# A change to a kernel

A Trainium2 kernel in raw Bass. Each change is traced through the code before it is run; then its result is given, and at the end why.

## The inputs

The reference program's inputs, by name, type and shape:

~~~text
x: float32 [8, 128, 256]
ctx_2048: float32 [8, 128, 256]
L0_xattn_theta_w: float32 [64, 128]
L0_xattn_theta_b: float32 [64]
L0_xattn_phi_w: float32 [64, 128]
L0_xattn_phi_b: float32 [64]
L0_xattn_g_w: float32 [64, 128]
L0_xattn_g_b: float32 [64]
L0_xattn_ln_gamma: float32 [64, 256]
L0_xattn_ln_beta: float32 [64, 256]
L0_xattn_out_w: float32 [128, 64]
L0_xattn_out_b: float32 [128]
L0_ffn_conv_w: float32 [256, 2]
L0_ffn_Wq: float32 [256, 128]
L0_ffn_Wk: float32 [256, 128]
L0_ffn_Wv: float32 [256, 256]
L0_ffn_Wg: float32 [256, 256]
L0_ffn_router_w: float32 [16, 16, 2]
L0_ffn_Wout: float32 [256, 256]
L1_xattn_gamma: float32 []
L1_ffn_router_w: float32 [256, 64]
L1_ffn_router_bias: float32 [64]
L1_ffn_wg: float32 [64, 256, 64]
L1_ffn_wu: float32 [64, 256, 64]
L1_ffn_wd: float32 [64, 64, 256]
L1_ffn_swg: float32 [2, 256, 256]
L1_ffn_swu: float32 [2, 256, 256]
L1_ffn_swd: float32 [2, 256, 256]
~~~

## The kernel

This version passes the check below. Parts that the changes do not touch are left out, as marked.

~~~python
import numpy as np
import concourse.bass as bass
from concourse import mybir
from contextlib import ExitStack
F32 = mybir.dt.float32
BF16 = mybir.dt.bfloat16
ALU = mybir.AluOpType
ACT = mybir.ActivationFunctionType
X_AXIS = mybir.AxisListType.X
P = 128
# ... lines 11 to 16 stand in the diff
class Shared:
    pass
def stage_a(nc, shared, x, ctx_in, theta_wT, phi_wT, g_wT, out_wT2, col_consts, gamma2, beta2):
    stack = ExitStack()
    with stack:
        def sb(name, shape, dt=F32):
            return stack.enter_context(nc.sbuf_tensor(name, shape, dt))
        sem = shared.sem
        NP = NB // 2
        X, C, ident, half = shared.X, shared.C, shared.ident, shared.half
# ... lines 27 to 30 left out
        cols = sb("cols", [P, 4])
        gamma = sb("gamma", [P, T])
# ... lines 33 to 35 left out
        mv = sb("mv", [P, NB, 2])
        vare = sb("vare", [P, NB])
        rstd = sb("rstd", [P, NB])
        xn = sb("xn", [P, 2, 2, T])
# ... lines 40 to 46 left out
        pT = sb("pT", [P, 4, T])
# ... lines 48 to 52 left out
        trs = sb("trs", [P, 1])
        h1 = sb("h1", [P, T])
        h2 = sb("h2", [P, T])
# ... lines 56 to 61 stand in the diff
        s_mv = sem("mv_ready")
        s_rstd = sem("rstd_ready")
        s_xn = sem("xn_ready")
# ... lines 65 to 70 left out
        s_ex = sem("exp_done")
# ... lines 72 to 83 left out
        s_h3 = sem("h3_ready")
        s_h = sem("h_ready")
        s_o = sem("o_done")
# ... lines 87 to 98 stand in the diff
            pool.memset(blk64[:, :], 0.0).then_inc(s_id, 1)
            pool.memset(half[:, :], -0.5).then_inc(s_id, 1)
            pool.wait_ge(s_id, 3)
            pool.affine_select(out=ident[:, :], in_=ident[:, :], compare_op=ALU.not_equal, fill=1.0, base=0,
# ... lines 103 to 105 left out
            pool.wait_ge(s_id, 5)
            pool.memset(blk64[64:128, 64:128], 1.0 / 64).then_inc(s_id, 1)
            pool.wait_ge(s_id, 6)
# ... lines 109 to 114 stand in the diff
                pool.tensor_tensor(h2[:, :], h1[:, :], gamma[:, :], ALU.mult).then_inc(s_h2, 1)
                pool.wait_ge(s_h2, i + 1)
                pool.tensor_tensor(h3[:, :], h2[:, :], beta[:, :], ALU.add).then_inc(s_h3, 1)
                pool.wait_ge(s_xa, i + 1)
                pool.wait_ge(sc_, 16)
                pool.tensor_tensor(X[:, 2 * i:2 * i + 2, :], xa[:, :, :], C[:, 2 * i:2 * i + 2, :], ALU.add).then_inc(s_x1, 1)
        @block.scalar
        def _(act):
            act.dma_start(cols[:, :], col_consts).then_inc(sw, 16)
            act.dma_start(thw[:, :], theta_wT).then_inc(sw, 16)
            act.dma_start(phw[:, :], phi_wT).then_inc(sw, 16)
            act.dma_start(gw[:, :], g_wT).then_inc(sw, 16)
            act.dma_start(C[:, :, :], ctx_in.rearrange("b p t -> p b t")).then_inc(sc_, 16)
            act.dma_start(outw[:, :, :], out_wT2).then_inc(sw, 16)
            act.dma_start(gamma[:, :], gamma2).then_inc(sw, 16)
            act.dma_start(beta[:, :], beta2).then_inc(sw, 16)
            act.wait_ge(sw, 7 * 16)
            def front(i):
# ... lines 133 to 140 left out
                last.then_inc(s_ex, 1)
            def back(i):
                act.wait_ge(s_pt, i + 1)
                nc.scalar.copy(pT[:, 0:2, :], PS[4][:, :]).then_inc(s_pta, 1)
# ... lines 145 to 156 left out
        def _(dve):
            n = [0]
            def link(ins):
                n[0] += 1
                ins.then_inc(s_dv, 1)
                dve.wait_ge(s_dv, n[0])
# ... lines 163 to 169 left out
            nc.vector.tensor_scalar(vare[:, :], mv[:, :, 1], EPS, None, ALU.add).then_inc(s_mv, 1)
            dve.wait_ge(s_rstd, 1)
            def xnorm(i):
# ... lines 173 to 178 left out
                last.then_inc(s_xn, 1)
# ... lines 180 to 190 left out
            def norm(i):
                s = i % 2
                dve.wait_ge(s_ex, i + 1)
                link(nc.vector.reciprocal(prec[:, s, :], psums[:, s, :]))
                if i:
                    dve.wait_ge(s_pt, i)
                for k in range(4):
                    last = nc.vector.tensor_scalar(pn[:, k, :], pr[:, s, k, :], prec[:, s, k:k + 1], None, ALU.mult)
                last.then_inc(s_pn, 1)
            def back(i):
# ... lines 201 to 220 left out
                nc.vector.scalar_tensor_tensor(xa[:, :, :], PS[7][:, :].rearrange("p (b t) -> p b t", b=2), outb,
                                               X[:, 2 * i:2 * i + 2, :], ALU.add, ALU.add).then_inc(s_xa, 1)
# ... lines 223 to 231 left out
        def _(pe):
            pe.wait_ge(sw, 7 * 16)
            pe.wait_ge(sc_, 16)
            pe.wait_ge(s_id, 6)
            def front(i):
# ... lines 237 to 241 left out
                pe.wait_ge(s_xn, i + 1)
# ... lines 243 to 253 left out
                if i:
                    pe.wait_ge(s_ex, i)
# ... lines 256 to 289 left out
            for i in range(NP + 1):
                if i < NP:
# ... lines 292 to 294 left out
def stage_b(nc, shared, conv_cols, w_qg, w_kv, rw, rot, w_out):
    stack = ExitStack()
    with stack:
        def sb(name, shape, dt=F32):
            return stack.enter_context(nc.sbuf_tensor(name, shape, dt))
        sem = shared.sem
        X, ident, half = shared.X, shared.ident, shared.half
# ... lines 302 to 308 stand in the diff
        wb = sb("b_wb", [P, 2, 384])
        wo = sb("b_wo", [P, 2, T])
        rws = sb("b_rw", [P, H, DV, 2])
# ... lines 312 to 317 left out
        mv = sb("b_mv", [P, L, 2])
        vare = sb("b_vare", [P, L])
        rstd = sb("b_rstd", [P, L])
        xn = sb("b_xn", [P, 2, 2, T])
# ... lines 322 to 327 left out
        D = sb("b_D", [P, L, H])
# ... lines 329 to 347 left out
        S = sb("b_S", [P, 2, L * H])
# ... lines 349 to 351 left out
        sq = sb("b_sq", [P, 4, T])
        vs = sb("b_vs", [P, 4 * H])
        ve = sb("b_ve", [P, 4 * H])
# ... lines 355 to 361 stand in the diff
        s_wd = sem("b_weights_ready")
        s_mv, s_rstd = sem("b_mv"), sem("b_rstd")
        s_xn, s_t, s_xt, s_y, s_xc, s_p = sem("b_xn"), sem("b_transposed"), sem("b_xT_sb"), sem("b_conv"), sem("b_xc"), sem("b_proj")
        s_qgd, s_kv = sem("b_qgd_sb"), sem("b_kv_sb")
        s_qr, s_kr = sem("b_q_rot"), sem("b_k_rot")
        s_abs, s_sg = sem("b_abs"), sem("b_sig")
        s_pr, s_s2, s_W, s_O = sem("b_prod"), sem("b_scores"), sem("b_W"), sem("b_O")
        s_red = sem("b_prod_used")
        s_sq, s_ve, s_vr, s_og, s_on, s_ot, s_ots, s_y2, s_x2 = (sem("b_" + n) for n in
            ("sq", "ve", "vr", "og", "on", "oT", "oT_sb", "wout", "x2"))
        s_dv, s_pl = sem("b_dve_chain"), sem("b_pool_chain")
        block = stack.enter_context(nc.Block())
        @block.sync
        def _(sp):
            sp.dma_start(cw[:, :, :], conv_cols).then_inc(s_cw, 16)
            sp.dma_start(wa[:, :, 0:384], w_qg.rearrange("(c p) n -> p c n", p=P)).then_inc(s_w, 16)
            sp.dma_start(wb[:, :, :], w_kv.rearrange("(c p) n -> p c n", p=P)).then_inc(s_w, 16)
# ... lines 379 to 384 stand in the diff
                sp.dma_start(rows[P * per * j:P * per * (j + 1), :].rearrange("(p t) d -> p t d", p=P), zeros[:, :].unsqueeze(1).broadcast_to([P, per, T])).then_inc(shared.s_zeroed, 16)
        @block.gpsimd
        def _(pool):
            n = [0]
            def link(ins):
# ... lines 390 to 395 stand in the diff
                link(pool.memset(lp1[:, l, :], float(l + 1)))
            link(pool.memset(XT[:, :, 0, :], 0.0))
            pool.memset(half[:, :], -0.5).then_inc(s_lp, 1)
            pool.wait_ge(s_lp, 1)
            pool.wait_ge(s_mv, 1)
            pool.tensor_tensor(rstd[:, :], vare[:, :], half[:, 0:L], ALU.pow).then_inc(s_rstd, 1)
            pool.wait_ge(s_tg, 16)
            def rot_k(g):
                pool.wait_ge(s_kv, 4 * (g + 1))
                ls = slice(4 * g, 4 * g + 4)
                k = KV[:, ls, 0:P]
                cos = trig[:, 0, ls, :].unsqueeze(2).broadcast_to([P, 4, 2 * H, 4])
                sin = trig[:, 1, ls, :].unsqueeze(2).broadcast_to([P, 4, H, 4])
# ... lines 409 to 414 left out
                pool.tensor_tensor(KR[:, ls, :], r1k[:, :, :], r2k[:, :, :], ALU.add).then_inc(s_kr, 1)
                pool.wait_ge(s_kr, g + 1)
            def prod_qk(l):
# ... lines 418 to 420 left out
                pool.tensor_tensor(prod[:, l % 2, 0:(l + 1) * P].rearrange("p (m x) -> p m x", m=l + 1),
                                   QR[:, l, :].unsqueeze(1).broadcast_to([P, l + 1, P]), KR[:, 0:l + 1, :], ALU.mult).then_inc(s_pr, 1)
            def gate(g):
                pool.wait_ge(s_ve, g + 1)
                pool.tensor_tensor(vr[:, :], ve[:, :], half[:, 0:4 * H], ALU.pow).then_inc(s_vr, 1)
# ... lines 426 to 438 left out
        def _(act):
            for g in range(NG + 1):
# ... lines 441 to 449 left out
                if g > 0:
                    for l in (2 * g - 2, 2 * g - 1):
                        act.wait_ge(s_p, l + 1)
                        bank = PS[2 + 2 * (l % 2)]
                        nc.scalar.activation(Q[:, l, :], bank[:, 0:P], ACT.Silu)
                        nc.scalar.activation(G[:, l, :], bank[:, P:P + T], ACT.Silu)
                        nc.scalar.copy(D[:, l, :], bank[:, 384:400]).then_inc(s_qgd, 1)
            act.wait_ge(s_abs, 1)
            nc.scalar.activation(sg[:, :, :], absd[:, :, :], ACT.Sigmoid).then_inc(s_sg, 1)
            for g in range(2):
# ... lines 460 to 463 left out
                for j in range(4):
# ... lines 465 to 468 left out
                    nc.scalar.copy(oT[:, l % 2, 0:T], PS[l % 2][:, 0:T]).then_inc(s_ots, 1)
        @block.vector
        def _(dve):
            n = [0]
            def link(ins):
                n[0] += 1
                ins.then_inc(s_dv, 1)
                dve.wait_ge(s_dv, n[0])
# ... lines 477 to 498 left out
            def norm(g):
                if g >= 2:
                    dve.wait_ge(s_t, g - 1)
                for j in range(2):
                    l = 2 * g + j
                    last = nc.vector.tensor_scalar(xn[:, g % 2, j, :], X[:, l, :], mv[:, l, 0:1], rstd[:, l:l + 1], ALU.subtract, ALU.mult)
                last.then_inc(s_xn, 1)
# ... lines 506 to 559 left out
            def attend(l):
# ... lines 561 to 569 left out
                nc.vector.reduce_sum(O[:, l, :], W[:, s, 0:m * T].rearrange("p (m x) -> p x m", m=m), X_AXIS).then_inc(s_O, 1)
            def head_norm(g):
# ... lines 572 to 575 left out
                nc.vector.tensor_scalar(ve[:, :], vs[:, :], 1.0 / DV, EPS, ALU.mult, ALU.add).then_inc(s_ve, 1)
            def scale(g):
                dve.wait_ge(s_vr, g + 1)
                dve.wait_ge(s_og, g + 1)
                nc.vector.tensor_tensor(on[:, g, :, :].rearrange("p l (h d) -> p (l h) d", h=H), og[:, :, :].rearrange("p l (h d) -> p (l h) d", h=H),
                                        vr[:, :].unsqueeze(2).broadcast_to([P, 4 * H, DV]), ALU.mult).then_inc(s_on, 1)
            def residual(l):
                dve.wait_ge(s_y2, l + 1)
                nc.vector.tensor_tensor(X[:, l, :], PS[2 + l % 2][:, 0:T], X[:, l, :], ALU.add).then_inc(s_x2, 1)
# ... lines 585 to 599 left out
        def _(pe):
            def transposes(g):
                pe.wait_ge(s_xn, g + 1)
# ... lines 603 to 628 left out
            for l in range(L):
# ... lines 630 to 638 left out
                for c in range(2):
                    last = nc.tensor.matmul(PS[2 + l % 2][:, 0:T], oT[:, l % 2, c * P:(c + 1) * P], wo[:, c, :], start=(c == 0), stop=(c == 1))
                last.then_inc(s_y2, 1)
def stage_c(nc, shared, gamma):
    stack = ExitStack()
    with stack:
        def sb(name, shape, dt=F32):
            return stack.enter_context(nc.sbuf_tensor(name, shape, dt))
        sem = shared.sem
# ... lines 648 to 725 stand in the diff
            def link(ins):
                n[0] += 1
# ... lines 728 to 786 stand in the diff
            def link(ins):
                n[0] += 1
                ins.then_inc(s_dv, 1)
                dve.wait_ge(s_dv, n[0])
            for b in range(NB):
                last = nc.vector.bn_stats(stats[:, b, :], X[:, b, :])
            link(last)
            for b in range(NB):
                last = nc.vector.bn_aggr(mv[:, b, :], stats[:, b, :])
# ... lines 796 to 828 stand in the diff
                for a in range(2):
# ... lines 830 to 846 stand in the diff
            for b in range(NB):
                if b >= 2:
                    pe.wait_ge(s_vz, b - 1)
                for c in range(NC):
# ... lines 851 to 914 stand in the diff
        NG = E // 4
# ... lines 916 to 921 stand in the diff
        iota = sb("d_iota", [P, E])
        iotai = sb("d_iotai", [P, E], I32)
        base_a = sb("d_base_a", [P, E])
# ... lines 925 to 931 left out
        mv = sb("d_mv", [P, NB, 2])
        vare = sb("d_vare", [P, NB])
        rstd = sb("d_rstd", [P, NB])
# ... lines 935 to 970 left out
        wgo = sgs[:, 0, :].rearrange("p (c t f) -> p c t f", c=2, f=F)
        wuo = sgs[:, 1, :].rearrange("p (c t f) -> p c t f", c=2, f=F)
        YD = shared.YD
        PS = [stack.enter_context(nc.psum_tensor(f"d_ps{i}", [P, 512], F32)) for i in range(8)]
        PGATE, PUP, PY, PX = PS[0:2], PS[2:4], PS[4:6], PS[6:8]
        def sems(*names):
            return [sem("d_" + n) for n in names]
        s_w, s_wd, s_const, s_mv, s_rstd, s_xn = sems("w_in", "wd_in", "consts", "mv", "rstd", "xn")
        s_t, s_xt, s_r, s_mask, s_rank, s_slot = sems("xT_done", "xT_sb", "router", "mask", "rank", "slots")
        s_lgm, s_ex, s_wt, s_eid, s_sc = sems("lg_minus_max", "exp", "weights", "overflow_experts", "scattered")
        s_sgu, s_ssg, s_sh, s_sy, s_shx = sems("sh_gate_up", "sh_silu", "sh_hidden", "sh_down", "sh_added")
        s_xg = sems("xg_in0", "xg_in1", "xg_in2")
        s_xo, s_px, s_xea, s_xed, s_gu = sems("overflow_in", "xg_transposed", "xgT_act", "xgT_dve", "gate_up")
# ... lines 984 to 989 stand in the diff
        wg_v = w_gate.rearrange("(c p) n -> p c n", p=P)
        wu_v = w_up.rearrange("(c p) n -> p c n", p=P)
        block = stack.enter_context(nc.Block())
        @block.sync
        def _(sp):
            sp.dma_start(wr[:, :, :], w_router.rearrange("(c p) n -> p c n", p=P)).then_inc(s_w, 16)
            sp.dma_start(bias[:, :], router_bias.partition_broadcast(P)).then_inc(s_w, 16)
            sp.dma_start(WD[:, E * F // P:, :], w_down[E * F:, :].rearrange("(c p) n -> p c n", p=P)).then_inc(s_w, 16)
            for q in range(4):
                n = E * F // P // 4
                sp.dma_start(WD[:, n * q:n * (q + 1), :], w_down[P * n * q:P * n * (q + 1), :].rearrange("(c p) n -> p c n", p=P)).then_inc(s_wd, 16)
            sp.wait_ge(s_sc, 16 * NPAIR)
            for g in range(NG):
                if g >= 3:
                    sp.wait_ge(s_px, g - 2)
                sp.dma_start(xg[:, g % 3, :, :], XG[512 * g:512 * (g + 1), :].rearrange("(t p) d -> p t d", p=P)).then_inc(s_xg[g % 3], 16)
            sp.wait_ge(s_eid, 1)
            def load_overflow(i, results_left=None):
                sp.dma_start(xgo[:, :, :], XG[bass.ds(ROW0 + i * 512, 512), :].rearrange("(t p) d -> p t d", p=P)).then_inc(s_xo, 16)
                for j in range(4):
                    e = sp.value_load(eidi[0:1, bass.ds(i * 4 + j, 1)], min_val=0, max_val=E - 1)
                    sp.dma_start(wgo[:, :, j, :], wg_v[:, :, bass.ds(e * F, F)]).then_inc(s_xo, 16)
                    if j == 3 and results_left is not None:
                        sp.wait_ge(s_yso, results_left)
                    sp.dma_start(wuo[:, :, j, :], wu_v[:, :, bass.ds(e * F, F)]).then_inc(s_xo, 16)
                    sp.dma_start(wdo[64 * (j % 2):64 * (j % 2) + 64, j // 2, :], w_down[bass.ds(e * F, F), :]).then_inc(s_xo, 16)
# ... lines 1016 to 1021 left out
            for b in range(NB):
                sp.wait_ge(s_x4, b + 1)
                sp.dma_start(out[b], X[:, b, :]).then_inc(s_out, 16)
            sp.wait_ge(s_out, 16 * NB)
        @block.gpsimd
        def _(pool):
            n = [0]
            def link(ins):
                n[0] += 1
                ins.then_inc(s_pl, 1)
                pool.wait_ge(s_pl, n[0])
# ... lines 1033 to 1042 left out
            pool.wait_ge(s_mv, 1)
            pool.tensor_tensor(rstd[:, :], vare[:, :], half[:, 0:NB], ALU.pow).then_inc(s_rstd, 1)
            pool.wait_ge(shared.s_zeroed, 16 * shared.n_zero_dmas)
            pool.wait_ge(s_xn, NB)
# ... lines 1047 to 1065 left out
            for i in range(NPAIR):
                b, k = i // K, i % K
                if k == 0 and b >= 2:
                    pool.wait_ge(s_x4, b - 1)
                if i == 0:
                    pool.wait_ge(s_px, NG)
                pool.indirect_dma_start(out=xg[:, b % 2, k, :], out_offset=None, in_=YD[:, :],
# ... lines 1073 to 1078 stand in the diff
            act.wait_ge(s_lgm, 1)
            nc.scalar.activation(lb[:, :, :], lb[:, :, :], ACT.Exp).then_inc(s_ex, 1)
            for n in range(2 * NSH):
# ... lines 1082 to 1085 left out
            for g in range(NG + 1):
                if g < NG:
# ... lines 1088 to 1090 left out
                    nc.scalar.copy(xgT[:, g % 2, 0, :, :], PX[0][:, :].rearrange("p (t n) -> p t n", t=4)).then_inc(s_xea, 1)
# ... lines 1092 to 1096 left out
                if g:
# ... lines 1098 to 1101 left out
                    nc.scalar.copy(ysb[:, m % 2, 0:4:2, :], PY[0][:, :].rearrange("p (t n) -> p t n", t=2)).then_inc(s_ya, 1)
            act.wait_ge(s_eid, 1)
            n_over = act.value_load(eidi[0:1, OVER_TILES:OVER_TILES + 1], min_val=0, max_val=OVER_TILES - 1)
            with act.Fori(0, NOG) as i:
                with act.If(i * 4 < n_over):
                    act.wait_ge(s_px, i + (NG + 1))
                    nc.scalar.copy(xgT[:, 0, 0, :, :], PX[0][:, :].rearrange("p (t n) -> p t n", t=4)).then_inc(s_xea, 1)
# ... lines 1109 to 1111 left out
                    nc.scalar.copy(yso[:, 0:4:2, :], PY[0][:, :].rearrange("p (t n) -> p t n", t=2)).then_inc(s_ya, 1)
        @block.vector
        def _(dve):
            n = [0]
            def link(ins):
                n[0] += 1
                ins.then_inc(s_dv, 1)
                dve.wait_ge(s_dv, n[0])
# ... lines 1120 to 1125 left out
            nc.vector.tensor_scalar(vare[:, :], mv[:, :, 1], EPS, None, ALU.add).then_inc(s_mv, 1)
            dve.wait_ge(s_rstd, 1)
            for b in range(NB):
                nc.vector.tensor_scalar(XN[:, b, :], X[:, b, :], mv[:, b, 0:1], rstd[:, b:b + 1], ALU.subtract, ALU.mult).then_inc(s_xn, 1)
# ... lines 1130 to 1143 left out
            with nc.allow_low_precision(reason="counts of 0 and 1"):
                nc.vector.reduce_sum(mask[:, :, :], oh[:, :, :, :].rearrange("p b k e -> p b e k"), X_AXIS).then_inc(s_mask, 1)
            link(nc.vector.tensor_reduce(nmx[:, :], lg[:, :, :], X_AXIS, ALU.max, negate=True))
            nc.vector.tensor_tensor(lb[:, :, :], lg[:, :, :], nmx[:, :].unsqueeze(2).broadcast_to([P, NB, E]), ALU.add).then_inc(s_lgm, 1)
# ... lines 1148 to 1162 left out
            for q in range(2):
                bs = slice(4 * q, 4 * q + 4)
# ... lines 1165 to 1190 left out
            nc.vector.tensor_tensor(wt[:, :, :], wk[:, :, :], rden[:, :].unsqueeze(2).broadcast_to([P, NB, K]), ALU.mult).then_inc(s_wt, 1)
# ... lines 1192 to 1231 left out
        def _(pe):
            for b in range(NB):
                pe.wait_ge(s_xn, b + 1)
                if b >= 2:
                    pe.wait_ge(s_xt, b - 1)
                bank = PX[0] if b % 2 == 0 else PY[1]
# ... lines 1238 to 1250 left out
            def shared_gate_up(n):
# ... lines 1252 to 1254 left out
                for bank, w in ((PGATE, WG), (PUP, WU)):
                    for c in range(2):
                        last = nc.tensor.matmul(bank[n % 2][:, :], w[:, c, E * F + P * fc:E * F + P * (fc + 1)],
                                                XT[:, c, 4 * tg:4 * tg + 4, :], start=(c == 0), stop=(c == 1))
                last.then_inc(s_sgu, 1)
            def shared_down(m):
# ... lines 1261 to 1263 left out
                for j in range(2):
                    b = 2 * m + j
                    for fc in range(NSH):
# ... lines 1267 to 1273 stand in the diff
            nc.tensor.matmul(PX[1][:, :], tril[:, :], mask[:, :, :], start=True, stop=False)
            for b in range(NB - 1):
                nc.tensor.matmul(PX[1][:, E * (b + 1):], ones[:, :], mask[:, b, :].unsqueeze(1).broadcast_to([P, NB - 1 - b, E]), start=False, stop=(b == NB - 2))
# ... lines 1277 to 1292 left out
            def gate_up(slot, wg, wu):
                for bank, w in ((PGATE[slot], wg), (PUP[slot], wu)):
                    for j in range(2):
                        for c in range(2):
                            for s in range(2):
                                last = nc.tensor.matmul(bank[64 * s:64 * s + 64, j * P:(j + 1) * P], w(c, 2 * j + s), xgT[:, slot, c, 2 * j + s, :],
# ... lines 1299 to 1305 left out
            def first_half(g):
                pe.wait_ge(s_xg[g % 3], 16 * (g // 3 + 1))
                if g:
                    pe.wait_ge(s_xea, g)
# ... lines 1310 to 1315 stand in the diff
                pe.wait_ge(s_xea, g + 1)
                pe.wait_ge(s_xed, g + 1)
                if g >= 2:
                    pe.wait_ge(s_h, g - 1)
                gate_up(g % 2, lambda c, t: WG[:, c, F * (4 * g + t):F * (4 * g + t + 1)], lambda c, t: WU[:, c, F * (4 * g + t):F * (4 * g + t + 1)])
# ... lines 1321 to 1345 left out
def build(nc, x, ctx_in, theta_wT, phi_wT, g_wT, out_wT2, col_consts, gamma2, beta2,
          conv_cols, w_qg, w_kv, rw, rot, w_out, gamma,
          w_router, router_bias, w_gate, w_up, w_down, out):
    stack = ExitStack()
    with stack:
        shared = Shared()
        shared.sem = lambda name: stack.enter_context(nc.semaphore(name))
        shared.X = stack.enter_context(nc.sbuf_tensor("X", [P, NB, T], F32))
        shared.C = stack.enter_context(nc.sbuf_tensor("C", [P, NB, T], F32))
        shared.ident = stack.enter_context(nc.sbuf_tensor("ident", [P, P], F32))
# ... lines 1356 to 1369 stand in the diff
    from concourse import mybir as _mybir
    from concourse.bass_utils import run_bass_kernel_spmd as _run
    a = {k: np.asarray(v) for k, v in inputs.items()}
    two = lambda m: np.ascontiguousarray(np.concatenate([m, m], axis=0))
    def own_half(w):
        z = np.zeros_like(w)
        return np.stack([np.concatenate([w, z]), np.concatenate([z, w])], axis=1)
    host = {
        "x": a["x"], "ctx_in": a["ctx_2048"],
        "theta_wT": a["L0_xattn_theta_w"].T, "phi_wT": a["L0_xattn_phi_w"].T, "g_wT": a["L0_xattn_g_w"].T,
        "out_wT2": own_half(a["L0_xattn_out_w"].T),
        "col_consts": np.stack([two(a["L0_xattn_theta_b"]), two(a["L0_xattn_phi_b"]), two(a["L0_xattn_g_b"]), a["L0_xattn_out_b"]], axis=1),
        "gamma2": two(a["L0_xattn_ln_gamma"]), "beta2": two(a["L0_xattn_ln_beta"]),
# ... lines 1383 to 1409 left out
~~~

## The check

Each version is built for the chip and then run in the instruction-level simulator with its race detector on. The run must end, and the outputs must be finite and agree with the reference within bounds. A version can fail by a data race, a semaphore race, a deadlock, NaN or inf, wrong values, a read of memory that it has not written, or a refusal by the build. The simulator fills memory that was never written with NaN and refuses most reads of bytes that still belong to an earlier tile.

## Change 1, to the kernel above

~~~diff
--- before.py
+++ after.py
@@ -11,6 +11,8 @@
 NB = 8
 T = 256
 EPS = 1e-5
+QPART = (0, 1, 2, 0, 1, 0)
+KPART = (0, 0, 0, 1, 1, 2)
 N_EXPERT = 64
 OVER_TILES = 32
 N_TILES = N_EXPERT + OVER_TILES
@@ -56,6 +58,7 @@
         h3 = sb("h3", [P, T])
         hr = sb("hr", [P, T])
         xa = sb("xa", [P, 2, T])
+        ksp, kr = shared.ksp, sb("kr", [P, 2, T])
         PS = [stack.enter_context(nc.psum_tensor(f"ps{i}", [P, 512], F32)) for i in range(8)]
         sx, sc_, sw = sem("x_in"), sem("ctx_in"), sem("w_in")
         s_id = sem("ident_ready")
@@ -87,12 +90,16 @@
         s_xa = sem("xa_ready")
         s_x1 = sem("x1_ready")
         s_dv = sem("dve_chain")
+        s_ks, s_kr = sem("ctx_split"), sem("ctx_rest")
         thb, phb, gb, outb = (cols[:, j:j + 1] for j in range(4))
         block = stack.enter_context(nc.Block())
         @block.sync
         def _(sp):
             sp.dma_start(X[:, 0:2, :], x[0:2].rearrange("b p t -> p b t")).then_inc(sx, 16)
             sp.dma_start(X[:, 2:NB, :], x[2:NB].rearrange("b p t -> p b t")).then_inc(sx, 16)
+            sp.wait_ge(s_ks, 3 * NP)
+            for h in range(8):
+                sp.dma_start(shared.kd[:, :, :, h, :].rearrange("d j b t -> d (j b) t"), ksp[16 * h:16 * h + 16, :, :, :].rearrange("p j b t -> p (j b) t")).then_inc(shared.s_kd, 16)
         @block.gpsimd
         def _(pool):
             pool.memset(ident[:, :], 0.0).then_inc(s_id, 1)
@@ -109,6 +116,16 @@
             pool.wait_ge(s_mv, 1)
             pool.tensor_tensor(rstd[:, :], vare[:, :], half[:, 0:NB], ALU.pow).then_inc(s_rstd, 1)
             for i in range(NP):
+                bs = slice(2 * i, 2 * i + 2)
+                pool.wait_ge(sc_, 16)
+                pool.tensor_copy(ksp[:, 0, bs, :], C[:, bs, :]).then_inc(s_ks, 1)
+                pool.wait_ge(s_ks, 3 * i + 1)
+                pool.tensor_tensor(kr[:, :, :], C[:, bs, :], ksp[:, 0, bs, :], ALU.subtract).then_inc(s_kr, 1)
+                pool.wait_ge(s_kr, i + 1)
+                pool.tensor_copy(ksp[:, 1, bs, :], kr[:, :, :]).then_inc(s_ks, 1)
+                pool.wait_ge(s_ks, 3 * i + 2)
+                pool.tensor_tensor(ksp[:, 2, bs, :], kr[:, :, :], ksp[:, 1, bs, :], ALU.subtract).then_inc(s_ks, 1)
+                pool.wait_ge(s_ks, 3 * i + 3)
                 pool.wait_ge(s_tv, i + 1)
                 pool.tensor_tensor(trs[:, :], tm[:, 3:4], half[:, 0:1], ALU.pow).then_inc(s_tr, 1)
                 pool.wait_ge(s_h1, i + 1)
@@ -302,7 +319,8 @@
         L, H, DK, DV = NB, 16, 8, 16
         NG = L // 2
         zeros = sb("b_zeros", [P, T])
-        s_z = sem("b_zeros_ready")
+        one3 = sb("b_one3", [3, 8 * T], BF16)
+        s_z, s_one3 = sem("b_zeros_ready"), sem("b_ones_ready")
         shared.n_zero_dmas = 8
         cw = sb("b_cw", [P, 2, 2])
         wa = sb("b_wa", [P, 2, 400])
@@ -355,7 +373,7 @@
         vr = sb("b_vr", [P, 4 * H])
         og = sb("b_og", [P, 4, T])
         on = sb("b_on", [P, 2, 4, T])
-        oT = sb("b_oT", [P, 2, 2 * T])
+        oT = xn[:, :, :, :].rearrange("p a j t -> p a (j t)")
         PS = [stack.enter_context(nc.psum_tensor(f"b_ps{i}", [P, 512], F32)) for i in range(8)]
         s_w, s_cw, s_rw, s_wo, s_tg = sem("b_w_in"), sem("b_cw_in"), sem("b_rw_in"), sem("b_wo_in"), sem("b_trig_in")
         s_lp = sem("b_consts")
@@ -379,6 +397,11 @@
             sp.dma_start(rws[:, :, :, :], rw.partition_broadcast(P)).then_inc(s_rw, 16)
             sp.dma_start(trig[:, :, :, :], rot.partition_broadcast(P)).then_inc(s_tg, 16)
             sp.dma_start(wo[:, :, :], w_out.rearrange("(c p) n -> p c n", p=P)).then_inc(s_wo, 16)
+            sp.wait_ge(shared.s_kd, 16 * 8)
+            for j, part in enumerate(KPART):
+                sp.dma_start(shared.KS[16 * j:16 * (j + 1), :, :, :], shared.kd[:, part, :, :, :]).then_inc(shared.s_kin, 16)
+            sp.wait_ge(s_one3, 1)
+            sp.dma_start(shared.KS[96:99, :, :, :].rearrange("j b h t -> j b (h t)"), one3[:, :].unsqueeze(1).broadcast_to([3, NB, 8 * T])).then_inc(shared.s_kin, 16)
             sp.wait_ge(s_z, 1)
             per = N_TILES // 6
             for j, rows in [(j, shared.XG) for j in range(6)] + [(4, shared.YD), (5, shared.YD)]:
@@ -390,6 +413,8 @@
                 n[0] += 1
                 ins.then_inc(s_pl, 1)
                 pool.wait_ge(s_pl, n[0])
+            pool.memset(one3[:, :], 1.0).then_inc(s_one3, 1)
+            pool.wait_ge(s_one3, 1)
             pool.memset(zeros[:, :], 0.0).then_inc(s_z, 1)
             pool.wait_ge(s_z, 1)
             for l in range(L):
@@ -648,78 +673,63 @@
         X, C, ident, half = shared.X, shared.C, shared.ident, shared.half
         H, D = 8, 16
         NC = T // P
-        QPART = (0, 1, 2, 0, 1, 0)
-        KPART = (0, 0, 0, 1, 1, 2)
         ROWS = 6 * D
+        GROUPS = ((0, 2), (2, NB))
         gam = sb("c_gamma", [P, 1])
         stats = sb("c_stats", [P, NB, 6])
         mv = sb("c_mv", [P, NB, 2])
         vare = sb("c_vare", [P, NB])
         rstd = sb("c_rstd", [P, NB])
-        ksp = sb("c_ksp", [P, 3, NB, T], BF16)
-        kr = sb("c_kr", [P, NB, T])
-        KS = sb("c_KS", [P, NB, H, T], BF16)
+        KS = shared.KS
         VZ = sb("c_VZ", [P, NB, NC, 2, 4, 32])
         OZ = sb("c_OZ", [P, 2, 32])
-        xn = sb("c_xn", [P, 2, T])
-        qsp = sb("c_qsp", [P, 2, 3, T], BF16)
-        qr = sb("c_qr", [P, 2, T])
-        QS = sb("c_QS", [P, 2, H, T], BF16)
-        one3 = QS[0:3, 1, :, :].rearrange("p h t -> p (h t)")
+        xn = sb("c_xn", [P, NB, T])
+        qr = sb("c_qr", [P, NB, T])
+        qsp = [sb(f"c_qsp{g}", [P, 3, hi - lo, T], BF16) for g, (lo, hi) in enumerate(GROUPS)]
+        QS = sb("c_QS", [P, NB, H, T], BF16)
         nm = sb("c_nm", [P, 2, H, NC])
         nmr = sb("c_nmr", [16, P])
         nmT = sb("c_nmT", [16, P])
         nms = sb("c_nms", [16, 2, 3, P], BF16)
         pT = sb("c_pT", [P, 2, NC, H, T])
-        rinv, ret = kr[:, 0:2, :], kr[:, 2:4, :]
-        kd = nc.dram_tensor("k_parts", (3, P, NB, T), BF16, kind="Internal").ap()
+        pvz = sb("c_pvz_sb", [P, 2, 2 * T])
+        minus1 = sb("c_minus1", [P, T])
+        rinv = sb("c_rinv", [P, T])
+        ret = sb("c_ret", [P, 2, T])
         md = nc.dram_tensor("max_parts", (NB, 16, 3, P), BF16, kind="Internal").ap()
-        qd = nc.dram_tensor("q_parts", (NB, 3, P, T), BF16, kind="Internal").ap()
+        qd = [nc.dram_tensor(f"q_parts{g}", (D, 3, hi - lo, H, T), BF16, kind="Internal").ap() for g, (lo, hi) in enumerate(GROUPS)]
         PM = [stack.enter_context(nc.psum_tensor(f"c_pm{i}", [P, 512], F32)) for i in range(2)]
         PE2 = [stack.enter_context(nc.psum_tensor(f"c_pe{i}", [P, 1024], F32)) for i in range(2)]
-        PV = stack.enter_context(nc.psum_tensor("c_pv", [P, 512], F32))
-        PZ = stack.enter_context(nc.psum_tensor("c_pz", [P, 512], F32))
-        s_gam, s_ks, s_kd, s_kin, s_one, s_ones = sem("c_gamma_in"), sem("c_ksplit"), sem("c_k_stored"), sem("c_k_loaded"), sem("c_ones"), sem("c_one_rows")
-        s_mv, s_rstd, s_xn = sem("c_mv"), sem("c_rstd"), sem("c_xn")
-        s_qh, s_qr1, s_qm, s_q = sem("c_q_hi"), sem("c_q_rest"), sem("c_q_mid"), sem("c_q_lo")
+        PVZ = stack.enter_context(nc.psum_tensor("c_pvz", [P, 512], F32))
+        PT = stack.enter_context(nc.psum_tensor("c_pt", [P, 512], F32))
+        PV, PZ = PVZ[:, 0:T], PVZ[:, T:2 * T]
+        s_gam, s_one = sem("c_gamma_in"), sem("c_ones")
+        s_mv, s_rstd, s_q = sem("c_mv"), sem("c_rstd"), sem("c_q_split")
         s_qd = [sem(f"c_q_stored{j}") for j in range(2)]
         s_qin = [sem(f"c_q_loaded{j}") for j in range(2)]
         s_vt, s_vz = sem("c_v_transposed"), sem("c_v_sb")
         s_m1, s_mx, s_mt, s_ms = sem("c_scores"), sem("c_max"), sem("c_maxT"), sem("c_max_split")
-        s_md = sem("c_max_stored")
-        s_mtc = sem("c_maxT_sb")
-        s_min = [sem(f"c_max_loaded{j}") for j in range(2)]
-        s_s2, s_ex, s_pv, s_ri, s_ret, s_x3 = sem("c_scoresT"), sem("c_exp"), sem("c_pv_done"), sem("c_rinv"), sem("c_ret"), sem("c_x3")
+        s_md, s_mtc, s_min = sem("c_max_stored"), sem("c_maxT_sb"), sem("c_max_loaded")
+        s_s2, s_ex, s_pv, s_pvc, s_ret, s_x3 = sem("c_scoresT"), sem("c_exp"), sem("c_pv_done"), sem("c_pvz_copied"), sem("c_ret"), sem("c_x3")
         s_dv, s_pl = sem("c_dve_chain"), sem("c_pool_chain")
+        def parts_of_q(eng, g):
+            lo, hi = GROUPS[g]
+            eng.wait_ge(s_q, g + 1)
+            for h in range(H):
+                eng.dma_start(qd[g][:, :, :, h, :].rearrange("d j b t -> d (j b) t"), qsp[g][D * h:D * (h + 1), :, :, :].rearrange("p j b t -> p (j b) t")).then_inc(s_qd[g], 16)
+            eng.wait_ge(s_qd[g], 16 * H)
+            for j, part in enumerate(QPART):
+                eng.dma_start(QS[D * j:D * (j + 1), lo:hi, :, :], qd[g][:, part, :, :, :]).then_inc(s_qin[g], 16)
         block = stack.enter_context(nc.Block())
         @block.sync
         def _(sp):
-            sp.wait_ge(s_ks, 4)
-            sp.dma_start(kd.rearrange("j p b t -> p j b t"), ksp[:, :, :, :]).then_inc(s_kd, 16)
-            sp.wait_ge(s_kd, 16)
-            for j, part in enumerate(KPART):
-                for hb in range(0, NB, 4):
-                    for b in range(hb, hb + 4):
-                        sp.dma_start(KS[D * j:D * (j + 1), b, :, :], kd[part, :, b, :].rearrange("(h d) t -> d h t", d=D)).then_inc(s_kin, 16)
-            def parts_of_q(b):
-                sp.wait_ge(s_q, b + 1)
-                sp.dma_start(qd[b].rearrange("j p t -> p j t"), qsp[:, b % 2, :, :]).then_inc(s_qd[b % 2], 16)
-                sp.wait_ge(s_qd[b % 2], 16 * (b // 2 + 1))
-                if b >= 2:
-                    sp.wait_ge(s_s2, 4 * (b - 1))
-                for j, part in enumerate(QPART):
-                    sp.dma_start(QS[D * j:D * (j + 1), b % 2, :, :], qd[b, part].rearrange("(h d) t -> d h t", d=D)).then_inc(s_qin[b % 2], 16)
-            def rows_of_max(b):
+            parts_of_q(sp, 0)
+            for b in range(NB):
                 sp.wait_ge(s_ms, b + 1)
                 sp.dma_start(md[b], nms[:, b % 2, :, :]).then_inc(s_md, 16)
                 sp.wait_ge(s_md, 16 * (b + 1))
-                sp.dma_start(QS[ROWS:ROWS + 3, b % 2, :, :].rearrange("j h (c q) -> j (h c) q", c=NC), md[b].rearrange("r j q -> j r q")).then_inc(s_min[b % 2], 16)
-            parts_of_q(0)
-            rows_of_max(0)
-            sp.wait_ge(s_ones, 16)
-            for b in range(1, NB):
-                parts_of_q(b)
-                rows_of_max(b)
+                sp.dma_start(QS[ROWS:ROWS + 3, b, :, :].rearrange("j h (c q) -> j (h c) q", c=NC), md[b].rearrange("r j q -> j r q")).then_inc(s_min, 16)
+                sp.wait_ge(s_min, 16 * (b + 1))
         @block.gpsimd
         def _(pool):
             n = [0]
@@ -728,59 +738,38 @@
                 ins.then_inc(s_pl, 1)
                 pool.wait_ge(s_pl, n[0])
             pool.dma_start(gam[:, :], gamma.partition_broadcast(P)).then_inc(s_gam, 16)
-            link(pool.memset(one3, 1.0))
-            pool.dma_start(KS[ROWS:ROWS + 3, :, :, :].rearrange("j b h t -> j b (h t)"), one3.unsqueeze(1).broadcast_to([3, NB, H * T])).then_inc(s_ones, 16)
+            link(pool.memset(minus1[:, :], -1.0))
             link(pool.memset(OZ[:, :, :], 0.0))
             link(pool.memset(OZ[:, 0, 0:D], 1.0))
             pool.memset(OZ[:, 1, D:2 * D], 1.0).then_inc(s_one, 1)
-            pool.memset(VZ[:, :, :, :, :, :], 0.0).then_inc(s_one, 1)
             pool.wait_ge(s_mv, 1)
             pool.tensor_tensor(rstd[:, :], vare[:, :], half[:, 0:NB], ALU.pow).then_inc(s_rstd, 1)
-            pool.tensor_copy(ksp[:, 0, :, :], C[:, :, :]).then_inc(s_ks, 1)
-            pool.wait_ge(s_ks, 1)
-            link(pool.tensor_tensor(kr[:, :, :], C[:, :, :], ksp[:, 0, :, :], ALU.subtract))
-            pool.tensor_copy(ksp[:, 1, :, :], kr[:, :, :]).then_inc(s_ks, 1)
-            pool.wait_ge(s_ks, 2)
-            pool.tensor_tensor(ksp[:, 2, :, :], kr[:, :, :], ksp[:, 1, :, :], ALU.subtract).then_inc(s_ks, 2)
-            def split_q(b):
-                pool.wait_ge(s_qh, b + 1)
-                pool.tensor_tensor(qr[:, b % 2, :], xn[:, b % 2, :], qsp[:, b % 2, 0, :], ALU.subtract).then_inc(s_qr1, 1)
-                pool.wait_ge(s_qm, b + 1)
-                pool.tensor_tensor(qsp[:, b % 2, 2, :], qr[:, b % 2, :], qsp[:, b % 2, 1, :], ALU.subtract).then_inc(s_q, 1)
-            def add(b):
+            pool.memset(VZ[:, :, :, :, :, :], 0.0).then_inc(s_one, 1)
+            for b in range(NB):
+                pool.wait_ge(s_pvc, b + 1)
+                if b >= 2:
+                    pool.wait_ge(s_x3, b - 1)
+                link(pool.tensor_tensor(rinv[:, :], pvz[:, b % 2, T:2 * T], minus1[:, :], ALU.pow))
+                pool.tensor_tensor(ret[:, b % 2, :], pvz[:, b % 2, 0:T], rinv[:, :], ALU.mult).then_inc(s_ret, 1)
                 pool.wait_ge(s_ret, b + 1)
-                pool.tensor_tensor(X[:, b, :], ret[:, b % 2, :], X[:, b, :], ALU.add).then_inc(s_x3, 1)
-            split_q(0)
-            for b in range(NB):
-                if b + 1 < NB:
-                    split_q(b + 1)
-                if b:
-                    add(b - 1)
-            add(NB - 1)
         @block.scalar
         def _(act):
-            def hi_mid(b):
-                act.wait_ge(s_xn, b + 1)
+            parts_of_q(act, 1)
+            def take_values(b):
+                act.wait_ge(s_pv, b + 1)
                 if b >= 2:
-                    act.wait_ge(s_qd[b % 2], 16 * (b // 2))
-                nc.scalar.copy(qsp[:, b % 2, 0, :], xn[:, b % 2, :]).then_inc(s_qh, 1)
-                act.wait_ge(s_qr1, b + 1)
-                nc.scalar.copy(qsp[:, b % 2, 1, :], qr[:, b % 2, :]).then_inc(s_qm, 1)
-            hi_mid(0)
-            hi_mid(1)
-            act.wait_ge(shared.s_zeroed, 16 * shared.n_zero_dmas)
-            for b in range(NB):
-                n = shared.w_gate.shape[1] // NB
-                for buf, w in ((shared.WG, shared.w_gate), (shared.WU, shared.w_up)):
-                    act.dma_start(buf[:, :, n * b:n * (b + 1)], w[:, n * b:n * (b + 1)].rearrange("(c p) n -> p c n", p=P)).then_inc(shared.s_wgu, 16)
+                    act.wait_ge(s_ret, b - 1)
+                nc.scalar.copy(pvz[:, b % 2, :], PVZ[:, :]).then_inc(s_pvc, 1)
+            for b in range(NB):
                 for u in range(4):
                     act.wait_ge(s_s2, 4 * b + u + 1)
                     if b >= 2 and u == 0:
                         act.wait_ge(s_pv, b - 1)
                     nc.scalar.activation(pT[:, b % 2, u // 2, 4 * (u % 2):4 * (u % 2) + 4, :], PE2[u % 2][:, :].rearrange("p (h q) -> p h q", h=4),
                                          ACT.Exp, scale=D ** -0.5).then_inc(s_ex, 1)
-                if b + 2 < NB:
-                    hi_mid(b + 2)
+                if b:
+                    take_values(b - 1)
+            take_values(NB - 1)
         @block.vector
         def _(dve):
             n = [0]
@@ -796,33 +785,33 @@
             link(last)
             nc.vector.tensor_scalar(vare[:, :], mv[:, :, 1], EPS, None, ALU.add).then_inc(s_mv, 1)
             dve.wait_ge(s_rstd, 1)
-            def norm(b):
-                if b >= 2:
-                    dve.wait_ge(s_q, b - 1)
-                nc.vector.tensor_scalar(xn[:, b % 2, :], X[:, b, :], mv[:, b, 0:1], rstd[:, b:b + 1], ALU.subtract, ALU.mult).then_inc(s_xn, 1)
-            def maxima(b):
-                for h in range(H):
-                    dve.wait_ge(s_m1, H * b + h + 1)
-                    nc.vector.tensor_reduce(nm[:, b % 2, h, :], PM[h % 2][:, :].rearrange("p (c l) -> p c l", c=NC), X_AXIS, ALU.max, negate=True).then_inc(s_mx, 1)
+            for g, (lo, hi) in enumerate(GROUPS):
+                for b in range(lo, hi):
+                    last = nc.vector.tensor_scalar(xn[:, b, :], X[:, b, :], mv[:, b, 0:1], rstd[:, b:b + 1], ALU.subtract, ALU.mult)
+                link(last)
+                link(nc.vector.tensor_copy(qsp[g][:, 0, :, :], xn[:, lo:hi, :]))
+                link(nc.vector.tensor_tensor(qr[:, lo:hi, :], xn[:, lo:hi, :], qsp[g][:, 0, :, :], ALU.subtract))
+                link(nc.vector.tensor_copy(qsp[g][:, 1, :, :], qr[:, lo:hi, :]))
+                nc.vector.tensor_tensor(qsp[g][:, 2, :, :], qr[:, lo:hi, :], qsp[g][:, 1, :, :], ALU.subtract).then_inc(s_q, 1)
+            def maxima(b, h):
+                dve.wait_ge(s_m1, H * b + h + 1)
+                if b >= 2 and h == 0:
+                    dve.wait_ge(s_mt, b - 1)
+                nc.vector.tensor_reduce(nm[:, b % 2, h, :], PM[h % 2][:, :].rearrange("p (c l) -> p c l", c=NC), X_AXIS, ALU.max, negate=True).then_inc(s_mx, 1)
             def split_max(b):
                 dve.wait_ge(s_mt, b + 1)
                 if b >= 2:
-                    dve.wait_ge(s_min[b % 2], 16 * (b // 2))
-                nc.vector.tensor_copy(nmT[:, :], PM[0][0:16, 0:P]).then_inc(s_mtc, 1)
+                    dve.wait_ge(s_md, 16 * (b - 1))
+                nc.vector.tensor_copy(nmT[:, :], PT[0:16, 0:P]).then_inc(s_mtc, 1)
                 dve.wait_ge(s_mtc, b + 1)
                 link(nc.vector.tensor_copy(nms[:, b % 2, 0, :], nmT[:, :]))
                 link(nc.vector.tensor_tensor(nmr[:, :], nmT[:, :], nms[:, b % 2, 0, :], ALU.subtract))
                 link(nc.vector.tensor_copy(nms[:, b % 2, 1, :], nmr[:, :]))
                 nc.vector.tensor_tensor(nms[:, b % 2, 2, :], nmr[:, :], nms[:, b % 2, 1, :], ALU.subtract).then_inc(s_ms, 1)
+                dve.wait_ge(s_ms, b + 1)
             def finish(b):
-                dve.wait_ge(s_pv, b + 1)
-                nc.vector.reciprocal(rinv[:, b % 2, :], PZ[:, 0:T]).then_inc(s_ri, 1)
-                dve.wait_ge(s_ri, b + 1)
-                if b >= 2:
-                    dve.wait_ge(s_x3, b - 1)
-                nc.vector.scalar_tensor_tensor(ret[:, b % 2, :], PV[:, 0:T], gam[:, :], rinv[:, b % 2, :], ALU.mult, ALU.mult).then_inc(s_ret, 1)
-            norm(0)
-            norm(1)
+                dve.wait_ge(s_ret, b + 1)
+                nc.vector.scalar_tensor_tensor(X[:, b, :], ret[:, b % 2, :], gam[:, :], X[:, b, :], ALU.mult, ALU.add).then_inc(s_x3, 1)
             dve.wait_ge(s_one, 2)
             for b in range(NB):
                 dve.wait_ge(s_vt, b + 1)
@@ -830,17 +819,24 @@
                     last = nc.vector.tensor_copy(VZ[:, b, :, a, :, D * a:D * (a + 1)],
                                                  PM[b % 2][:, 0:T].rearrange("p (c i n) -> p c i n", c=NC, i=4)[:, :, :, D * a:D * (a + 1)])
                 last.then_inc(s_vz, 1)
-            maxima(0)
+            for h in range(H):
+                maxima(0, h)
             split_max(0)
+            for h in range(H):
+                maxima(1, h)
             dve.wait_ge(s_gam, 16)
             for b in range(NB):
+                if b >= 2:
+                    finish(b - 2)
+                if b + 2 < NB:
+                    maxima(b + 2, 0)
+                    maxima(b + 2, 1)
                 if b + 1 < NB:
-                    maxima(b + 1)
                     split_max(b + 1)
                 if b + 2 < NB:
-                    norm(b + 2)
-                if b:
-                    finish(b - 1)
+                    for h in range(2, H):
+                        maxima(b + 2, h)
+            finish(NB - 2)
             finish(NB - 1)
         @block.tensor
         def _(pe):
@@ -851,64 +847,65 @@
                     last = nc.tensor.transpose(PM[b % 2][:, c * P:(c + 1) * P], C[:, b, c * P:(c + 1) * P], ident[:, :])
                 last.then_inc(s_vt, 1)
             pe.wait_ge(s_vz, NB)
-            pe.wait_ge(s_kin, 16 * 6 * NB)
+            pe.wait_ge(shared.s_kin, 16 * 7)
             pe.wait_ge(s_one, 2)
-            pe.wait_ge(s_ones, 16)
             def scores(b, h):
-                if h == 0:
-                    pe.wait_ge(s_qin[b % 2], 96 * (b // 2 + 1))
-                    if b:
-                        pe.wait_ge(s_mtc, b)
+                if h == 0 and b in (0, GROUPS[1][0]):
+                    pe.wait_ge(s_qin[0 if b == 0 else 1], 16 * 6)
                 if H * b + h >= 2:
                     pe.wait_ge(s_mx, H * b + h - 1)
                 for c in range(NC):
-                    last = nc.tensor.matmul(PM[h % 2][:, c * T:(c + 1) * T], QS[0:ROWS, b % 2, h, c * P:(c + 1) * P], KS[0:ROWS, b, h, :], start=True, stop=True)
+                    last = nc.tensor.matmul(PM[h % 2][:, c * T:(c + 1) * T], QS[0:ROWS, b, h, c * P:(c + 1) * P], KS[0:ROWS, b, h, :], start=True, stop=True)
                 last.then_inc(s_m1, 1)
             def max_rows(b):
                 pe.wait_ge(s_mx, H * (b + 1))
-                nc.tensor.transpose(PM[0][0:16, 0:P], nm[:, b % 2, :, :].rearrange("p h c -> p (h c)"), ident[:, :]).then_inc(s_mt, 1)
+                if b:
+                    pe.wait_ge(s_mtc, b)
+                nc.tensor.transpose(PT[0:16, 0:P], nm[:, b % 2, :, :].rearrange("p h c -> p (h c)"), ident[:, :]).then_inc(s_mt, 1)
             def scores_t(b, u):
                 c, h0 = u // 2, 4 * (u % 2)
                 if u == 0:
-                    pe.wait_ge(s_min[b % 2], 16 * (b // 2 + 1))
+                    pe.wait_ge(s_min, 16 * (b + 1))
                 if 4 * b + u >= 2:
                     pe.wait_ge(s_ex, 4 * b + u - 1)
                 for k in range(4):
-                    last = nc.tensor.matmul(PE2[u % 2][:, k * T:(k + 1) * T], KS[0:ROWS + 3, b, h0 + k, c * P:(c + 1) * P], QS[0:ROWS + 3, b % 2, h0 + k, :], start=True, stop=True)
+                    last = nc.tensor.matmul(PE2[u % 2][:, k * T:(k + 1) * T], KS[0:ROWS + 3, b, h0 + k, c * P:(c + 1) * P], QS[0:ROWS + 3, b, h0 + k, :], start=True, stop=True)
                 last.then_inc(s_s2, 1)
             def values(b, u):
                 c, a = u // 2, u % 2
                 if u == 0:
                     pe.wait_ge(s_ex, 4 * (b + 1))
                     if b:
-                        pe.wait_ge(s_ret, b)
-                for bank, w in ((PV, VZ[:, b, c, a, :, :]), (PZ, None)):
+                        pe.wait_ge(s_pvc, b)
+                for out_, w in ((PV, VZ[:, b, c, a, :, :]), (PZ, None)):
                     for i in range(4):
-                        last = nc.tensor.matmul(bank[32 * i:32 * i + 32, 0:T], OZ[:, a, :] if w is None else w[:, i, :], pT[:, b % 2, c, 2 * i + a, :],
+                        last = nc.tensor.matmul(out_[32 * i:32 * i + 32, :], OZ[:, a, :] if w is None else w[:, i, :], pT[:, b % 2, c, 2 * i + a, :],
                                                 start=(u == 0), stop=(u == 3))
                 if u == 3:
                     last.then_inc(s_pv, 1)
             for h in range(H):
                 scores(0, h)
             max_rows(0)
+            for h in range(H):
+                scores(1, h)
             for b in range(NB + 1):
                 for u in range(4):
                     if b < NB:
                         scores_t(b, u)
-                    if b + 1 < NB:
-                        scores(b + 1, 2 * u)
-                        scores(b + 1, 2 * u + 1)
+                    if b + 2 < NB:
+                        scores(b + 2, 2 * u)
+                        scores(b + 2, 2 * u + 1)
+                    if u == 0 and b + 1 < NB:
+                        max_rows(b + 1)
                     if b:
                         values(b - 1, u)
-                if b + 1 < NB:
-                    max_rows(b + 1)
 def stage_d(nc, shared, w_router, router_bias, w_gate, w_up, w_down, out):
     stack = ExitStack()
     with stack:
         def sb(name, shape, dt=F32):
             return stack.enter_context(nc.sbuf_tensor(name, shape, dt))
         sem = shared.sem
-        X, ident, half, WG, WU, XG = shared.X, shared.ident, shared.half, shared.WG, shared.WU, shared.XG
+        X, ident, half, XG = shared.X, shared.ident, shared.half, shared.XG
         E, F, K = N_EXPERT, 64, 4
         I32, U32 = mybir.dt.int32, mybir.dt.uint32
         FW = w_gate.shape[1]
@@ -916,6 +913,8 @@
         NOG = OVER_TILES // 4
         NSH = (FW - E * F) // P
         NPAIR = NB * K
+        WG = sb("d_WG", [P, 2, FW])
+        WU = sb("d_WU", [P, 2, FW])
         WD = sb("d_WD", [P, FW // P, T])
         wr = sb("d_wr", [P, 2, E])
         bias = sb("d_bias", [P, E])
@@ -984,6 +983,7 @@
         s_sg, s_h, s_py, s_ya, s_yd = sems("silu", "hidden", "down", "y_act", "y_dve")
         s_yst = sems("y_stored0", "y_stored1")
         s_yso, = sems("y_overflow_stored")
+        s_wsh, s_wgu = sems("shared_gu_in", "routed_gu_in")
         s_yg = sems("y_gathered0", "y_gathered1")
         s_x4, s_out, s_dv, s_pl = sems("x4", "out_stored", "dve_chain", "pool_chain")
         ROW0 = E * P
@@ -1073,6 +1073,12 @@
                                         in_offset=bass.IndirectOffsetOnAxis(ap=slots[:, i:i + 1], axis=0)).then_inc(s_yg[b % 2], 16)
         @block.scalar
         def _(act):
+            act.dma_start(WG[:, :, E * F:], wg_v[:, :, E * F:]).then_inc(s_wsh, 16)
+            act.dma_start(WU[:, :, E * F:], wu_v[:, :, E * F:]).then_inc(s_wsh, 16)
+            for q in range(4):
+                cols = slice(E * F // 4 * q, E * F // 4 * (q + 1))
+                act.dma_start(WG[:, :, cols], wg_v[:, :, cols]).then_inc(s_wgu, 16)
+                act.dma_start(WU[:, :, cols], wu_v[:, :, cols]).then_inc(s_wgu, 16)
             for b in range(NB):
                 act.wait_ge(s_t, b + 1)
                 nc.scalar.copy(XT[:, :, b, :], (PX[0] if b % 2 == 0 else PY[1])[:, 0:T].rearrange("p (c t) -> p c t", c=2)).then_inc(s_xt, 1)
@@ -1267,7 +1273,7 @@
                         last = nc.tensor.matmul(PY[m % 2][:, j * T:(j + 1) * T], hs[:, fc, (b % 4) * P:(b % 4 + 1) * P], WD[:, E * F // P + fc, :],
                                                 start=(fc == 0), stop=(fc == NSH - 1))
                 last.then_inc(s_sy, 1)
-            pe.wait_ge(shared.s_wgu, 2 * 16 * NB)
+            pe.wait_ge(s_wsh, 32)
             shared_gate_up(0)
             shared_gate_up(1)
             pe.wait_ge(s_mask, 1)
@@ -1310,6 +1316,7 @@
                     pe.wait_ge(s_xed, g)
                 transposes(xg[:, g % 3, :, :])
             first_half(0)
+            pe.wait_ge(s_wgu, 16 * 8)
             pe.wait_ge(s_shx, 4)
             pe.wait_ge(s_sh, 2 * NSH)
             for g in range(NG):
@@ -1356,14 +1363,14 @@
         shared.half = stack.enter_context(nc.sbuf_tensor("half", [P, 64], F32))
         shared.YD = nc.dram_tensor("expert_rows_out", (N_TILES * P, T), F32, kind="Internal").ap()
         shared.XG = nc.dram_tensor("expert_rows_in", (N_TILES * P, T), F32, kind="Internal").ap()
-        shared.s_wgu = shared.sem("wgu_in")
+        shared.kd = nc.dram_tensor("k_parts", (16, 3, NB, 8, T), BF16, kind="Internal").ap()
         shared.s_zeroed = shared.sem("expert_rows_zeroed")
-        shared.w_gate, shared.w_up = w_gate, w_up
-        stage_a(nc, shared, x, ctx_in, theta_wT, phi_wT, g_wT, out_wT2, col_consts, gamma2, beta2)
-        stage_b(nc, shared, conv_cols, w_qg, w_kv, rw, rot, w_out)
-        shared.WG = stack.enter_context(nc.sbuf_tensor("WG", [P, 2, w_gate.shape[1]], F32))
-        shared.WU = stack.enter_context(nc.sbuf_tensor("WU", [P, 2, w_up.shape[1]], F32))
-        stage_c(nc, shared, gamma)
+        shared.s_kd, shared.s_kin = shared.sem("k_stored"), shared.sem("k_loaded")
+        with nc.sbuf_tensor("KS", [P, NB, 8, T], BF16) as shared.KS:
+            with nc.sbuf_tensor("ksp", [P, 3, NB, T], BF16) as shared.ksp:
+                stage_a(nc, shared, x, ctx_in, theta_wT, phi_wT, g_wT, out_wT2, col_consts, gamma2, beta2)
+                stage_b(nc, shared, conv_cols, w_qg, w_kv, rw, rot, w_out)
+            stage_c(nc, shared, gamma)
         stage_d(nc, shared, w_router, router_bias, w_gate, w_up, w_down, out)
 def kernel(**inputs):
     import concourse.bacc as _bacc
~~~

### Trace

1. Hunks in order.
   - QPART and KPART become module constants.
   - Stage A gains `kr` and `shared.ksp`, the semaphores `s_ks`/`s_kr`, eight stores to `shared.kd`, and a Pool split of C.
   - Stage B gains `one3` (BF16, 4096 B) and `s_one3`; `oT` becomes a view of `xn`; sync loads KS, counted on `s_kin`.
   - Stage C gets a new layout: full-size `xn`, `qr`, `QS`; one bank `PVZ` for values and denominators; a bank `PT`; a new schedule. Its act queue loses the weight loads and `act.wait_ge(shared.s_zeroed, ...)`.
   - Stage D owns `WG`/`WU`, with `s_wsh`/`s_wgu`.
   - `build` nests KS around stages A to C, and ksp around A and B.

2. Stage A split. At i=0, the copy to part 0 makes `s_ks` 1, the subtract makes `s_kr` 1, and the copy to part 1 and the second subtract make `s_ks` 2 and 3. At i=3 the waits are 10, 11, 12. Every write of `kr` follows a wait on its last reader, `3*i+3`. Sync waits `3 * NP` = 12, the final count. C is loaded under `sc_` 16. All operands are SBUF, legal for Pool. Closed.

3. kd and KS shapes. `ksp[16h:16h+16]` is 16 partitions × 3 × 8 × 256, and kd's slice for h is `d (j b) t`, 16 × 24 × 256. Eight stores give `s_kd` 128, which stage B waits for (`16 * 8`). Six KS loads cover rows 0–95 and the ones cover 96–98; seven increments make `s_kin` 112, and stage C waits `16 * 7`. ksp's reads are over before stage B ends, because sync waited for them.

4. `oT` over `xn`. Are xn's readers finished when act copies into oT? The readers are the PE transposes of groups 0 to 3. The oT copies read PE results produced later on the same queue, and the Trainium skill says matmuls complete in program order. The wait of that copy stands among left-out lines, but the copy needs it in any case for `PS[l % 2]`. No failure is shown here.

5. Q splits. Group 0 covers b=0,1 and group 1 covers 2..7. DVE links each step, and `s_q` reaches 1 and 2. Each `parts_of_q` makes 8 stores (128 on `s_qd[g]`) and 6 loads (96 on `s_qin[g]`). PE waits 96 at b=0 and at b=2. The max rows land in QS 96–98, and `scores_t(b,0)` waits `s_min` at `16*(b+1)`.

6. Stage C progress. PE runs scores(0), max_rows(0), scores(1), and then at b=0: scores_t(0,0), scores(2,0), scores(2,1), max_rows(1). DVE runs maxima(0), split_max(0), maxima(1), and then for b=0: maxima(2,0), maxima(2,1), split_max(1), maxima(2,2..7). The orders match. max_rows(1) needs `s_mx` 16, already reached. values(0) at b=1 needs `s_ex` 4; act copies after the exps of b=1; values(1) needs `s_pvc` 1. At the end, take_values(7) follows values(7,3), and finish(7) waits `s_ret` 8. No cycle is found.

7. PVZ. Values use columns 0–255 and denominators columns 256–511 of one 2 KiB bank. For u=0, PV writes its four quadrants with `start=(u == 0)`, then PZ writes the same quadrants, also with start. Does the second start touch the first group? The Trainium skill's PSUM page states that a first matmul clears the written-bits of the whole 2 KiB bank on the quadrants written. PV's bits are therefore cleared after its u=0 partial sum. At u=1, `start` is False, so PV finds clear bits and overwrites; u=2 and u=3 add. The chunk-0 contribution of the even heads (c=0, a=0) is lost, while PZ stays complete. By that rule the values are finite and wrong for every b.

8. Lifetime of stage B memory. Sync's last work in stage B is the zero fill, reading `zeros[:, :]` in eight DMAs that increment `shared.s_zeroed`; the next printed line is `@block.gpsimd`, so sync does not wait for them. Formerly WG was allocated where stage B's first tensor `zeros` had been, and act ran `act.wait_ge(shared.s_zeroed, 16 * shared.n_zero_dmas)` directly before loading WG. That wait is removed.

9. What lies over `zeros` now? In stage B the order is KS, ksp (3·8·256·2 = 12288 B), zeros (1024 B), one3 (4096 B). Counted from the end of KS, zeros is at 12288–13312 and one3 at 13312–17408. Stage C frees ksp and starts there: gam 4, stats 192, mv 64, vare 32, rstd 32, about 324 B before padding. VZ is 8·2·2·4·32·4 = 16384 B, so it spans about 324–16708. It covers all of zeros and most of one3; OZ follows, inside one3's remainder. Small padding does not change this.

10. Does a wait order VZ's write after those DMA reads? Pool in stage C runs the minus1 and OZ memsets, `pool.wait_ge(s_mv, 1)`, the pow, then `pool.memset(VZ...)`. None waits on `s_zeroed` or `s_kin`. `pe.wait_ge(shared.s_kin, 16 * 7)` is on PE, after the transposes, and cannot hold Pool back. The remaining `s_zeroed` wait is in stage D. An engine meeting between blocks could order instructions but not these outstanding sync DMAs; the Trainium skill makes the completion semaphore the ordering a kernel author has. Some stage B lines are left out; the printed ones show no such wait, and the removed act wait stood just where the old overlay needed it.

11. Stage D. WG and WU are loaded under `s_wsh` 32 (shared) and `s_wgu` 128 (eight loads); PE waits for both before its reads. Closed.

12. Weighing. Two faults stand. On a chip, by the PSUM page's rule, the PVZ bank gives wrong values on every schedule. The overwrite of zeros and one3 while DMA reads of them are unordered is met at the start of stage C, and the race detector works on ordering, so it should stop the run before any comparison. The forecast is a data race between the zero-fill or ones DMA reads and Pool's stage C memsets, with wrong values behind it as the second candidate.

Verdict before the run: it fails with a data race (chance of passing: 3 in 100).

### Result

The version failed with a data race.

~~~text
RaceCondition: Single-core race (core 0)
WRITE(c_OZ) without proper synchronization with prior op READ(b_one3) that updates k_loaded to 112, but this WRITE only waited on k_loaded >= 0. The prior op is SDMA packets on HWDGE queue of SP (qSPDynamicHW) engines 0,1,2 (#22 on engine 0).
Prior Instruction I-602 :  SP DMACopy wait:S[b_ones_ready]>=1 out=[dt.bfloat16@KS_set+1572864:[[16384, 3], [2048, 8], [1, 2048]]] in=[dt.bfloat16@b_one3_set:[[2048, 3], [0, 8], [1, 2048]]] queue=qSPDynamicHW mode=Copy oob_is_err=True cce_op=AluOpType.bypass single_packet=False ant_dge_precooked=False  update:S[k_loaded]+=16
Current Instruction I-1221 :  PL Memset wait:S[c_pool_chain]>=1 out=[dt.float32@c_OZ_set:[[64, 128], [1, 64]]] mode=Const constant=0  update:S[c_pool_chain]++1
~~~

## Trying a fix

Steps 9 and 10 found this: b_one3's DMA read brings k_loaded to 112, while Pool's c_OZ memset observes only 0. Pool must wait for k_loaded 112 and zeroed 128 before its memsets. Step 7's second start in PVZ is mended too.

~~~diff
--- before.py
+++ after.py
@@ -739,4 +739,6 @@
                 pool.wait_ge(s_pl, n[0])
             pool.dma_start(gam[:, :], gamma.partition_broadcast(P)).then_inc(s_gam, 16)
+            pool.wait_ge(shared.s_kin, 16 * 7)
+            pool.wait_ge(shared.s_zeroed, 16 * shared.n_zero_dmas)
             link(pool.memset(minus1[:, :], -1.0))
             link(pool.memset(OZ[:, :, :], 0.0))
@@ -881,5 +883,5 @@
                     for i in range(4):
                         last = nc.tensor.matmul(out_[32 * i:32 * i + 32, :], OZ[:, a, :] if w is None else w[:, i, :], pT[:, b % 2, c, 2 * i + a, :],
-                                                start=(u == 0), stop=(u == 3))
+                                                start=(u == 0 and w is not None), stop=(u == 3))
                 if u == 3:
                     last.then_inc(s_pv, 1)
~~~

Both counts are final totals issued in stage B, so neither wait can deadlock. Pool's OZ and VZ writes follow them, and the DVE write of xn inherits them through s_rstd. PV's start clears each quadrant's bits across the bank, so PZ's first matmul overwrites and both groups then add. The remaining risk is a fault in stage C or D that the race hid, or the simulator objecting to PZ opening without start. Chance of passing: 77 in 100.

The patched version stopped with an error in the simulator.

~~~text
RuntimeError: I-1903: start=False matmul into c_pvz outside an open accumulation group in that PSUM bank (none started, already stopped, or the data belongs to another group): missing start=True?
~~~

### A second try, on top of the first

The `b_one3` race no longer appears, but the first try's PSUM patch fell short: another fault, in `values`, now stops the run. I-1903 is a start=False matmul into `c_pvz` outside an open group. With `start=(u == 0 and w is not None)`, PZ at u=0 opens nothing: PV's starts name columns 0 to 255 and PZ writes columns 256 to 511. Clear bits would be enough for the sum, but this check wants an open group. Restoring PZ's start at u=0 would clear PV's bits while PV still has u=1 to 3 to add. A repair must give both groups a start and never hold both open in one quadrant. All eight banks are taken, so the groups run in turn: PV over u=0 to 3, then, once stopped, PZ over its four steps before `s_pv`.

~~~diff
--- before.py
+++ after.py
@@ -880,9 +880,12 @@
                     if b:
                         pe.wait_ge(s_pvc, b)
-                for out_, w in ((PV, VZ[:, b, c, a, :, :]), (PZ, None)):
-                    for i in range(4):
-                        last = nc.tensor.matmul(out_[32 * i:32 * i + 32, :], OZ[:, a, :] if w is None else w[:, i, :], pT[:, b % 2, c, 2 * i + a, :],
-                                                start=(u == 0 and w is not None), stop=(u == 3))
+                for i in range(4):
+                    nc.tensor.matmul(PV[32 * i:32 * i + 32, :], VZ[:, b, c, a, i, :], pT[:, b % 2, c, 2 * i + a, :],
+                                     start=(u == 0), stop=(u == 3))
                 if u == 3:
+                    for v in range(4):
+                        for i in range(4):
+                            last = nc.tensor.matmul(PZ[32 * i:32 * i + 32, :], OZ[:, v % 2, :], pT[:, b % 2, v // 2, 2 * i + v % 2, :],
+                                                    start=(v == 0), stop=(v == 3))
                     last.then_inc(s_pv, 1)
             for h in range(H):
~~~

PZ's starts come after every PV quadrant has stopped; they clear bits only, so PV's sums stay readable. All of pT is ready by the wait for s_ex 4 * (b + 1), and s_pv still follows the last reader, so slots and counts hold. The next PV start waits for s_pvc. What remains is a later fault in stage C's new order or stage D's weights that neither run has reached. Chance of passing: 84 in 100.

The patched version passed the check.

The run confirms that both fixes pass the check; the patched version was not run on a chip. It cures both faults, giving up PZ's interleaving and holding `rstd` behind the zero fill. By step 9's byte map, of Pool's memsets only the `VZ` memset writes over `zeros`, so "zeroed 128 before its memsets" asks too much: that wait could stand just before the `VZ` memset, after the `rstd` write. "PZ at u=0 opens nothing" is not shown: at u=3 PV's `stop` precedes PZ's start=False, which fits "already stopped". "A repair must give both groups a start" is false: one group could stay open until PZ's last matmul.

## Why change 1 failed

The deciding rule is the Trainium skill's, on its DMA page: only a DMA's full completion count shows that it is done. Before the change, act's wait on `s_zeroed` stood ahead of the `WG` load over `zeros`, and `one3` was a view of stage C's own `QS`. A chip could load overwritten ones into KS; how often is not run. In PSUM, one start clears the written-bits of both column ranges in its quadrant, and the simulator also wants each of this kernel's start=False matmuls inside an open group.

The trace in hindsight. The forecast was right, and by the right cause. Steps 8 to 10 decided it, and they hold: the unwaited source reads, the byte map and the list of Pool's waits. The result settles the doubt about the left-out stage B lines, as none of them supplies the order.

Step 4 rested on a left-out wait. Step 7's two starts were never run past the race. The first try removed the second start but left PV's `stop` at u=3 ahead of PZ's last matmuls, a place that the second try did not weigh. The patched version avoids both by running the groups in turn. The overwrite of `zeros` by VZ follows from the byte map but is not named by the message.

To carry over. When a change moves tensors between stages or removes a wait beside a load, lay out the reused bytes and check that every DMA still reading or writing the old tensors is ordered before each first write there, as by its completion count awaited, directly or through another engine's semaphore. When two sums share a PSUM bank, follow both the starts and the stops through every step.
